# A change to a kernel

A Trainium2 kernel in Tile for eight cores. Each change is traced through the code before it is run; then its result is given, and at the end why.

## The inputs

From the reference program:

~~~python
kernel_name = 'mk_decoder_postln_d1_seqx_r8_268561'
~~~

The reference program's inputs, by name, type and shape, before any split over the cores:

~~~text
x: bfloat16 [16, 128, 256]
ctx_2048: bfloat16 [16, 128, 256]
L0_attn_Wq: bfloat16 [256, 256]
L0_attn_bq: bfloat16 [256]
L0_attn_Wk: bfloat16 [64, 256]
L0_attn_bk: bfloat16 [64]
L0_attn_Wv: bfloat16 [64, 256]
L0_attn_bv: bfloat16 [64]
L0_attn_Wo: bfloat16 [256, 256]
L0_attn_bo: bfloat16 [256]
L0_attn_q_gain: bfloat16 [16]
L0_xattn_time_decay: bfloat16 [256]
L0_xattn_time_first: bfloat16 [256]
L0_ffn_up_weight: bfloat16 [1024, 256]
L0_ffn_down_weight: bfloat16 [256, 1024]
L0_ffn_up_scale: bfloat16 [1024]
L0_ffn_down_scale: bfloat16 [256]
L0_ffn_output_scale: bfloat16 [1]
~~~

## The kernel

This version passes the check below.

~~~python
import numpy as np
import ml_dtypes
from concourse import mybir
from concourse.replica_groups import get_cc_xor_peer_info
BF = mybir.dt.bfloat16
F32 = mybir.dt.float32
ALU = mybir.AluOpType
ACTF = mybir.ActivationFunctionType
AX = mybir.AxisListType
BIG = -1.0e30
NEG = -1.0e38
BOUND_BITS = 0x41400000
def input_shard_spec():
    s = ("core_a", "core_b", "hbm")
    return {"x": (s, None, None), "ctx_2048": (s, None, None)}
def _consts():
    bf = ml_dtypes.bfloat16
    p = np.arange(128)
    inv = 1.0 / 10000.0 ** (np.arange(0, 16, 2, dtype=np.float32) / 16)
    fr = np.outer(p.astype(np.float32), inv).astype(np.float32)
    cos, sin = np.cos(fr), np.sin(fr)
    rope = np.zeros((128, 2, 20, 16), np.float32)
    rope[:, 0, :, :8] = cos[:, None]
    rope[:, 0, :, 8:] = cos[:, None]
    rope[:, 1, :, :8] = sin[:, None]
    rope[:, 1, :, 8:] = -sin[:, None]
    rope[:, :, 16:20] *= 4.0
    r = np.arange(64)
    im = np.zeros((128, 128), np.float32)
    im[:, 0:64] = (p[:, None] % 64) == r[None]
    im[:, 64:128] = np.where((p[:, None] % 64) > r[None], BIG, 0.0)
    sel = np.zeros((8, 12, 128), np.float32)
    for pp in range(2):
        for gp in range(2):
            sel[pp * 4 + 2 * gp, pp * 2 + gp, 0:64] = 1.0
            sel[pp * 4 + 2 * gp + 1, pp * 2 + gp, 64:128] = 1.0
        for g in range(4):
            sel[pp * 4 + g, 4 + pp * 4 + g, :] = 1.0
    cen = np.zeros((128, 2, 256), np.float32)
    for t in range(2):
        cen[p, t, t * 128 + p] = 1.0
    cen -= 1.0 / 256
    return {
        "cen": cen.reshape(128, 512).astype(bf),
        "im": im.astype(bf),
        "rope": rope.reshape(128, 640).astype(bf),
        "sel": sel.reshape(8, 1536).astype(bf),
    }
def kernel(tc, ins, outs):
    nc = tc.nc
    out = outs[0]
    cst = {k: nc.inline_tensor(v, name="c_" + k) for k, v in _consts().items()}
    V, S, G, T = nc.vector, nc.scalar, nc.gpsimd, nc.tensor
    ld, la, lg = nc.sync.dma_start, nc.scalar.dma_start, nc.gpsimd.dma_start
    inp = {k: v[:] for k, v in ins.items()}
    with tc.sbuf_pool(name="cp", bufs=1) as cp, tc.sbuf_pool(name="wk", bufs=2) as wk, \
            tc.psum_pool(name="ps", bufs=2) as ps, tc.manual_schedule():
        im = cp.tile([128, 128], BF, name="im")
        idt = cp.tile([128, 128], BF, name="idt")
        ident = idt[:]
        xt = cp.tile([128, 2, 256], BF, name="xt")
        ct = cp.tile([128, 2, 256], BF, name="ct")
        wq = cp.tile([128, 2, 256], BF, name="wq")
        wkv = cp.tile([128, 256], BF, name="wkv")
        wo = cp.tile([128, 2, 256], BF, name="wo")
        up = cp.tile([128, 8, 256], BF, name="up")
        dn = cp.tile([128, 2, 1024], BF, name="dn")
        rope = cp.tile([128, 2, 20, 16], BF, name="rope")
        sel = cp.tile([128, 12, 128], BF, name="sel")
        brow = cp.tile([128, 384], BF, name="brow")
        bcol = cp.tile([128, 2], BF, name="bcol")
        bot = cp.tile([128, 2, 128], BF, name="bot")
        rows = cp.tile([4, 128], BF, name="rows")
        gain = cp.tile([128, 16], BF, name="gain")
        usb = cp.tile([128, 1024], BF, name="usb")
        dsb = cp.tile([128, 256], BF, name="dsb")
        osb = cp.tile([128, 1], BF, name="osb")
        cen = cp.tile([128, 2, 256], BF, name="cen")
        chk = cp.tile([1, 272], BF, name="chk")
        big = cp.tile([1, 1], F32, name="big")
        tk = [cp.tile([128, 1088], BF, name=f"tk{b}") for b in range(2)]
        warm = cp.tile([128, 512], BF, name="warm")
        V.memset(warm[:], 0.0)
        V.memset(brow[:], 0.0)
        def spin(n, cols=512):
            pw = ps.tile([128, 512], F32, tag="sc", name="pw")
            for i in range(n):
                T.matmul(pw[:, 0:cols], lhsT=warm[:, 0:128], rhs=warm[:, 0:cols], start=True, stop=True)
        spin(4)
        lg(out=wkv[64:128, :], in_=inp["L0_attn_Wv"])
        G.memset(ident, 0.0)
        G.affine_select(out=ident, in_=ident, compare_op=ALU.not_equal, fill=1.0, base=0, pattern=[[-1, 128]],
                        channel_multiplier=1)
        ld(out=xt[:], in_=inp["x"].rearrange("b p d -> p b d"))
        la(out=wq[:], in_=inp["L0_attn_Wq"].rearrange("(t p) d -> p t d", p=128))
        ld(out=wkv[0:64, :], in_=inp["L0_attn_Wk"])
        la(out=chk[:, 16:272], in_=inp["L0_xattn_time_first"].unsqueeze(0))
        S.preload_act_table_set("natural_log_exp_and_others")
        lg(out=brow[0:1, 0:256], in_=inp["L0_attn_bq"].unsqueeze(0))
        lg(out=brow[0:1, 256:320], in_=inp["L0_attn_bk"].unsqueeze(0))
        lg(out=brow[0:1, 320:384], in_=inp["L0_attn_bv"].unsqueeze(0))
        ld(out=rope[:].rearrange("p a h d -> p (a h d)"), in_=cst["rope"][:])
        ld(out=gain[:], in_=inp["L0_attn_q_gain"].partition_broadcast(128))
        ld(out=im[:], in_=cst["im"][:])
        ld(out=up[:, 0:4], in_=inp["L0_ffn_up_weight"].rearrange("(t p) d -> p t d", p=128)[:, 0:4])
        ld(out=wo[:], in_=inp["L0_attn_Wo"].rearrange("(t p) d -> p t d", p=128))
        ld(out=cen[:].rearrange("p t d -> p (t d)"), in_=cst["cen"][:])
        ld(out=rows[0:2, :], in_=inp["L0_xattn_time_decay"].rearrange("(a p) -> a p", p=128))
        ld(out=rows[2:4, :], in_=inp["L0_xattn_time_first"].rearrange("(a p) -> a p", p=128))
        ld(out=bcol[:], in_=inp["L0_attn_bo"].rearrange("(t p) -> p t", p=128))
        ld(out=up[:, 4:8], in_=inp["L0_ffn_up_weight"].rearrange("(t p) d -> p t d", p=128)[:, 4:8])
        ld(out=usb[:], in_=inp["L0_ffn_up_scale"].partition_broadcast(128))
        ld(out=dn[:], in_=inp["L0_ffn_down_weight"].rearrange("(t p) d -> p t d", p=128))
        ld(out=ct[:], in_=inp["ctx_2048"].rearrange("b p d -> p b d"))
        ld(out=dsb[:], in_=inp["L0_ffn_down_scale"].partition_broadcast(128))
        ld(out=osb[:], in_=inp["L0_ffn_output_scale"].partition_broadcast(128))
        ones = cp.tile([128, 128], BF, name="ones")
        V.memset(ones[:], 1.0)
        eps = cp.tile([128, 2], F32, name="eps")
        V.memset(eps[:, 0:1], 16 * 1.1920929e-07)
        V.memset(eps[:, 1:2], 1e-5)
        nm = [cp.tile([128, 2, 128], BF, name=f"nm{b}") for b in range(2)]
        ka = [cp.tile([128, 4, 64], BF, name=f"ka{b}") for b in range(2)]
        kb = [cp.tile([128, 4, 128], BF, name=f"kb{b}") for b in range(2)]
        va = [cp.tile([128, 2, 2, 17], BF, name=f"va{b}") for b in range(2)]
        vb = [cp.tile([128, 4, 17], BF, name=f"vb{b}") for b in range(2)]
        for b in range(2):
            V.memset(tk[b][:, 512:1088], 0.0)
            V.memset(kb[b][64:128, :, 0:64], 0.0)
            V.memset(va[b][:], 0.0)
            V.memset(va[b][0:64, :, 0, 16:17], 1.0)
            V.memset(va[b][64:128, :, 1, 16:17], 1.0)
            V.memset(vb[b][:, :, 16:17], 1.0)
        every = [cp.tile([128, 8, 256], BF, name=f"every{b}") for b in range(2)]
        def clear(eng, h, a, n):
            eng.memset(every[h][:].bitcast(F32)[:, a:a + n, :], 0.0)
        clear(V, 0, 1, 5)
        xT = [cp.tile([128, 2, 192], BF, name=f"xT{b}") for b in range(2)]
        wT = cp.tile([128, 2, 384], BF, name="wT")
        for b in range(2):
            pt = ps.tile([128, 2, 128], BF, tag="tp", name="pt")
            for t in range(2):
                T.transpose(pt[:, t, :], xt[:, b, t * 128:(t + 1) * 128], ident)
            V.tensor_copy(out=xT[b][:, :, 64:192], in_=pt[:])
            V.tensor_copy(out=xT[b][:, :, 0:64], in_=pt[:, :, 0:64])
        for t in range(2):
            pt = ps.tile([128, 384], BF, tag=("sc", "st")[t], name="pt")
            for e in range(2):
                T.transpose(pt[:, e * 128:(e + 1) * 128], wq[:, e, t * 128:(t + 1) * 128], ident)
            T.transpose(pt[:, 256:384], wkv[:, t * 128:(t + 1) * 128], ident)
            (V.tensor_copy if t else S.copy)(out=wT[:, t, :], in_=pt[:])
        def spread_bo():
            G.tensor_copy(out=bot[:], in_=bcol[:].unsqueeze(2).to_broadcast([128, 2, 128]))
        def mask_rows(b):
            for c in range(2):
                G.tensor_copy(out=tk[b][:, c * 512:c * 512 + 512].rearrange("p (j x) -> p j x", x=128)[:, :, 64:128],
                              in_=im[:, c * 64:64 + c * 64].unsqueeze(1).to_broadcast([128, 4, 64]))
        wdec = cp.tile([128, 2, 130], F32, name="wdec")
        exq = [cp.tile([128, 2, 130], BF, name=f"exq{b}") for b in range(2)]
        evq = [cp.tile([128, 2, 130], BF, name=f"evq{b}") for b in range(2)]
        G.memset(wdec[:], 0.0)
        for b in range(2):
            G.memset(exq[b][:], 0.0)
            G.memset(evq[b][:], 0.0)
        V.tensor_copy(out=chk[:, 0:16], in_=gain[0:1, :])
        V.tensor_reduce(out=big[:], in_=chk[:], axis=AX.X, op=ALU.max, apply_absolute_value=True)
        for c, eng in enumerate((V, G)):
            eng.tensor_mul(out=rope[:, c, 0:16, :], in0=rope[:, c, 0:16, :],
                           in1=gain[:].unsqueeze(2).to_broadcast([128, 16, 16]))
        mask_rows(0)
        qkb = [cp.tile([128, 20, 16], BF, name=f"qkb{b}") for b in range(2)]
        pqs = []
        def project():
            pqs.clear()
            for b in range(2):
                pq = ps.tile([128, 320], F32, tag="acc", name="pq")
                T.matmul(pq[:], lhsT=xT[b][:, 0, 64:192], rhs=wT[:, 0, 0:320], start=True, stop=False)
                T.matmul(pq[:], lhsT=xT[b][:, 1, 64:192], rhs=wT[:, 1, 0:320], start=False, stop=False)
                T.matmul(pq[:], lhsT=ones[:], rhs=brow[:, 0:320], start=False, stop=True)
                pqs.append(pq)
        def project_v():
            pv = ps.tile([128, 2, 2, 64], F32, tag="st", name="pv")
            for b in range(2):
                for h, lo in enumerate((64, 0)):
                    for t in range(2):
                        T.matmul(pv[:, b, h, :], lhsT=xT[b][:, t, lo:lo + 128], rhs=wT[:, t, 320:384], start=(t == 0), stop=False)
                    T.matmul(pv[:, b, h, :], lhsT=ones[:], rhs=brow[:, 320:384], start=False, stop=True)
            pqs.append(pv)
        def head_norm(b):
            pq = pqs[b]
            sq = wk.tile([128, 320], F32, name="sq")
            ss = wk.tile([128, 20], F32, name="ss")
            rr = wk.tile([128, 20], F32, name="rr")
            t1 = wk.tile([128, 20, 16], BF, name="t1")
            t2 = wk.tile([128, 20, 16], BF, name="t2")
            S.activation(out=sq[:], in_=pq[:], func=ACTF.Square)
            yield
            S.copy(out=qkb[b][:].rearrange("p h d -> p (h d)"), in_=pq[:])
            yield
            G.tensor_mul(out=t2[:, :, 0:8], in0=qkb[b][:, :, 8:16], in1=rope[:, 1, :, 0:8])
            yield
            V.tensor_reduce(out=ss[:], in_=sq[:].rearrange("p (h d) -> p h d", d=16), axis=AX.X, op=ALU.add)
            yield
            V.tensor_mul(out=t1[:], in0=qkb[b][:], in1=rope[:, 0])
            yield
            (G if b else V).tensor_mul(out=t2[:, :, 8:16], in0=qkb[b][:, :, 0:8], in1=rope[:, 1, :, 8:16])
            yield
            S.activation(out=rr[:], in_=ss[:], func=ACTF.Ln, bias=eps[:, 0:1])
            yield
            S.activation(out=rr[:], in_=rr[:], func=ACTF.Exp, scale=-0.5)
            yield
            V.tensor_add(out=t1[:], in0=t1[:], in1=t2[:])
            yield
            for part in ("kq" if b else "qk"):
                if part == "k":
                    V.tensor_mul(
                        out=tk[b][:, 512:1088].rearrange("p (g x) -> p g x", x=144)[:, :, 0:16],
                        in0=t1[:, 16:20, :],
                        in1=rr[:, 16:20].unsqueeze(2).to_broadcast([128, 4, 16]))
                else:
                    V.tensor_mul(
                        out=tk[b][:, 0:512].rearrange("p (j x) -> p j x", j=4)[:, :, 0:64]
                            .rearrange("p j (g d) -> p g j d", g=4),
                        in0=t1[:, 0:16, :].rearrange("p (g j) d -> p g j d", g=4),
                        in1=rr[:, 0:16].rearrange("p (g j) -> p g j", g=4).unsqueeze(3).to_broadcast([128, 4, 4, 16]))
                yield
        def v_copy(b):
            pv = pqs[2]
            cpy = S.copy
            cpy(out=vb[b][:, :, 0:16], in_=pv[:, b, 0].rearrange("p (g d) -> p g d", d=16))
            for i in range(2):
                cpy(out=va[b][i * 64:(i + 1) * 64, :, i, 0:16],
                    in_=pv[i * 64:(i + 1) * 64, b, 1].rearrange("p (a i d) -> p a i d", i=2, d=16)[:, :, i, :])
        qT = [cp.tile([128, 2, 4, 64], BF, name=f"qT{b}") for b in range(2)]
        pks = {}
        def k_transpose(b):
            pk = ps.tile([128, 4, 128], BF, tag="tp", name="pk")
            for g in range(4):
                T.transpose(pk[:, g, :], tk[b][:, 512 + g * 128:640 + g * 128], ident)
            (V.tensor_copy if b else S.copy)(out=ka[b][:], in_=pk[:, :, 0:64])
            pks[b] = pk
        def k_spread():
            S.copy(out=kb[0][:, :, 64:128], in_=pks[0][:, :, 64:128])
            V.tensor_copy(out=kb[0][0:64, :, 0:64], in_=ka[0][0:64, :, :])
        def q_transpose(b):
            pj = ps.tile([128, 4, 128], BF, tag="tp", name="pj")
            for j in range(4):
                T.transpose(pj[:, j, :], tk[b][:, j * 128:(j + 1) * 128], ident)
            V.tensor_copy(out=qT[b][:].rearrange("p c j q -> p j c q"), in_=pj[:].rearrange("p j (c q) -> p j c q", c=2))
            if b:
                V.tensor_copy(out=kb[b][:, :, 64:128], in_=pks[b][:, :, 64:128])
                V.tensor_copy(out=kb[b][0:64, :, 0:64], in_=ka[b][0:64, :, :])
        def layernorm(src, dst, early):
            st = wk.tile([128, 6], F32, tag="st6", name="st")
            mv = wk.tile([128, 2], F32, tag="mv", name="mv")
            rs = wk.tile([128, 2], F32, tag="rs", name="rs")
            V.bn_stats(out=st[:], in_=src)
            V.bn_aggr(out=mv[:], in_=st[:])
            yield
            S.activation(out=rs[:, 0:1], in_=mv[:, 1:2], func=ACTF.Ln, bias=eps[:, 1:2])
            if early:
                off = wk.tile([128, 256], F32, tag="off", name="off")
                V.tensor_scalar_sub(out=off[:], in0=src, scalar1=mv[:, 0:1])
            yield
            S.activation(out=rs[:, 1:2], in_=rs[:, 0:1], func=ACTF.Exp, scale=-0.5)
            yield
            if early:
                V.tensor_scalar_mul(out=dst, in0=off[:], scalar1=rs[:, 1:2])
            else:
                V.tensor_scalar(out=dst, in0=src, scalar1=mv[:, 0:1], scalar2=rs[:, 1:2],
                                op0=ALU.subtract, op1=ALU.mult)
        x1 = [cp.tile([128, 256], BF, name=f"x1{b}") for b in range(2)]
        woT = cp.tile([128, 2, 256], BF, name="woT")
        def attention(b):
            pa_ = ps.tile([128, 2, 4, 64], F32, tag="sc", name="pa_")
            for p in range(2):
                T.matmul(pa_[:, p], lhsT=qT[b][:, 0, 2 * p:2 * p + 2, :], rhs=ka[b][:], start=True, stop=True)
            V.tensor_reduce(out=nm[b][:, 0, 0:8].rearrange("p (a g) -> p a g", a=2), in_=pa_[:], axis=AX.X,
                            op=ALU.max, negate=True)
            yield
            pb0 = ps.tile([128, 4, 128], F32, tag="sc", name="pb0")
            T.matmul(pb0[:], lhsT=qT[b][:, 1, 0:2, :], rhs=kb[b][:], start=True, stop=True)
            V.tensor_reduce(out=nm[b][:, 1, 0:4], in_=pb0[:], axis=AX.X, op=ALU.max, negate=True)
            yield
            for part in ("sc", "st"):
                if part == "st":
                    pst = ps.tile([128, 2, 4, 64], F32, tag="st", name="pst")
                    for gp in range(2):
                        T.matmul(pst[:, gp], lhsT=ka[b][:, 2 * gp:2 * gp + 2, :], rhs=qT[b][:, 0],
                                 start=(gp == 0), stop=False)
                else:
                    pb1 = ps.tile([128, 4, 128], F32, tag="sc", name="pb1")
                    T.matmul(pb1[:], lhsT=qT[b][:, 1, 2:4, :], rhs=kb[b][:], start=True, stop=True)
                    V.tensor_reduce(out=nm[b][:, 1, 4:8], in_=pb1[:], axis=AX.X, op=ALU.max, negate=True)
                yield
            pm = ps.tile([128, 128], BF, tag="tp", name="pm")
            mt0 = wk.tile([128, 128], BF, tag="mt0", name="mt0")
            T.transpose(pm[:], nm[b][:, 0, :], ident)
            S.copy(out=mt0[:], in_=pm[:])
            psb = [ps.tile([128, 2, 4, 64], F32, tag="st", name="psb0")]
            for i in range(2):
                T.matmul(psb[0][:, i], lhsT=kb[b][:, i, :], rhs=qT[b][:, 1], start=(i == 0), stop=False)
            for gp in range(2):
                for p in range(2):
                    T.matmul(pst[:, gp, 2 * p:2 * p + 2, :], lhsT=sel[:, p * 2 + gp, :], rhs=mt0[:],
                             start=False, stop=(gp == 1 and p == 1))
            pe = wk.tile([128, 2, 4, 64], BF, tag="pea", name="pe")
            S.activation(out=pe[:], in_=pst[:], func=ACTF.Exp)
            yield
            pm = ps.tile([128, 128], BF, tag="tp", name="pm")
            mt1 = wk.tile([128, 128], BF, tag="mt1", name="mt1")
            T.transpose(pm[:], nm[b][:, 1, :], ident)
            S.copy(out=mt1[:], in_=pm[:])
            yield
            pes = []
            for gp in range(2):
                if gp:
                    psb.append(ps.tile([128, 2, 4, 64], F32, tag="st", name="psb1"))
                    for i in range(2):
                        T.matmul(psb[gp][:, i], lhsT=kb[b][:, 2 * gp + i, :], rhs=qT[b][:, 1], start=(i == 0), stop=False)
                for i in range(2):
                    for p in range(2):
                        T.matmul(psb[gp][:, i, 2 * p:2 * p + 2, :], lhsT=sel[:, 4 + p * 4 + 2 * gp + i, :], rhs=mt1[:],
                                 start=False, stop=(i == 1 and p == 1))
                pb = wk.tile([128, 2, 4, 64], BF, tag=f"peb{gp}", name="pb")
                S.activation(out=pb[:], in_=psb[gp][:], func=ACTF.Exp)
                pes.append(pb)
                yield
            yield from finish_attention(b, pe, pes)
        def finish_attention(b, pe, pes):
            po = ps.tile([128, 2, 2, 4, 17], F32, tag="acc", name="po")
            for gp in range(2):
                for p in range(2):
                    T.matmul(po[:, 0, p, 2 * gp:2 * gp + 2, :], lhsT=pe[:, gp, 2 * p:2 * p + 2, :],
                             rhs=va[b][:, gp], start=True, stop=True)
            for gp in range(2):
                for i in range(2):
                    for p in range(2):
                        T.matmul(po[:, 1, p, 2 * gp + i, :], lhsT=pes[gp][:, i, 2 * p:2 * p + 2, :],
                                 rhs=vb[b][:, 2 * gp + i, :], start=True, stop=True)
            def residual():
                pa = ps.tile([128, 256], F32, tag=("acc", "sc")[b], name="pa")
                for t in range(2):
                    T.matmul(pa[:], lhsT=xT[b][:, t, 64:192], rhs=cen[:, t, :], start=(t == 0), stop=False)
                    T.matmul(pa[:], lhsT=bot[:, t, :], rhs=cen[:, t, :], start=False, stop=False)
                return pa
            yield
            pov = po[:].rearrange("q c p g d -> q (c p g) d")
            rec = wk.tile([128, 16], F32, name="rec")
            V.reciprocal(out=rec[:], in_=pov[:, :, 16])
            on = wk.tile([128, 2, 128], BF, name="on")
            V.tensor_mul(out=on[:].rearrange("q c (h d) -> q (c h) d", d=16), in0=pov[:, :, 0:16],
                         in1=rec[:].unsqueeze(2).to_broadcast([128, 16, 16]))
            pa = residual() if b else None
            yield
            pt = ps.tile([128, 2, 128], BF, tag="tp", name="pt")
            for c in range(2):
                T.transpose(pt[:, :, c * 64:(c + 1) * 64], on[:, c, :], ident)
            oT = wk.tile([128, 2, 128], BF, name="oT")
            V.tensor_copy(out=oT[:], in_=pt[:])
            yield
            pa = pa or residual()
            yield
            T.matmul(pa[:], lhsT=oT[:, 0, :], rhs=woT[:, 0, :], start=False, stop=False)
            T.matmul(pa[:], lhsT=oT[:, 1, :], rhs=woT[:, 1, :], start=False, stop=True)
            yield
            junk = wk.tile([128, 256], BF, tag="junk", name="junk")
            rs = wk.tile([128, 2], F32, tag="rsw", name="rs")
            S.activation(out=junk[:], in_=pa[:], func=ACTF.Square, accum_out=rs[:, 0:1])
            S.activation(out=rs[:, 1:2], in_=rs[:, 0:1], func=ACTF.Ln, scale=1.0 / 256, bias=eps[:, 1:2])
            yield
            S.activation(out=rs[:, 1:2], in_=rs[:, 1:2], func=ACTF.Exp, scale=-0.5)
            yield
            if b:
                S.activation(out=x1[b][:], in_=pa[:], func=ACTF.Identity, scale=rs[:, 1:2])
            else:
                V.tensor_scalar_mul(out=x1[b][:], in0=pa[:], scalar1=rs[:, 1:2])
            yield
        def bounded_attention(b):
            es = []
            for part in range(3):
                pst = ps.tile([128, 2, 4, 64], F32, tag=("sc", "sc", "st")[part], name="pst")
                for i in range(2):
                    if part == 0:
                        T.matmul(pst[:, i], lhsT=ka[b][:, 2 * i:2 * i + 2, :], rhs=qT[b][:, 0], start=True, stop=True)
                    else:
                        T.matmul(pst[:, i], lhsT=kb[b][:, 2 * part - 2 + i, :], rhs=qT[b][:, 1], start=True, stop=True)
                pe = wk.tile([128, 2, 4, 64], BF, tag=f"fpe{part}", name="pe")
                S.activation(out=pe[:], in_=pst[:], func=ACTF.Exp)
                es.append(pe)
                yield
            yield from finish_attention(b, es[0], es[1:])
        upT = cp.tile([128, 2, 8, 128], BF, name="upT")
        dnT = cp.tile([128, 8, 256], BF, name="dnT")
        dsc = cp.tile([128, 256], BF, name="dsc")
        def prep_up(pieces):
            for t, hh in pieces:
                pt = ps.tile([128, 4, 128], BF, tag="st", name="pt")
                for i in range(4):
                    T.transpose(pt[:, i, :], up[:, hh * 4 + i, t * 128:(t + 1) * 128], ident)
                yield
                sl = upT[:, t, hh * 4:hh * 4 + 4, :]
                S.activation(out=sl, in_=pt[:], func=ACTF.Sign)
                yield
                G.tensor_mul(out=sl, in0=sl, in1=usb[:, hh * 512:hh * 512 + 512].rearrange("p (a b) -> p a b", a=4))
                yield
        DN_ON_DVE = ((2, 0), (3, 1))
        def prep_dn():
            pts = []
            def turn(hh):
                pt = ps.tile([128, 2, 256], BF, tag="sc" if hh == 3 else "st", name="pt")
                for i in range(2):
                    for t in range(2):
                        h = hh * 2 + i
                        T.transpose(pt[:, i, t * 128:(t + 1) * 128], dn[:, t, h * 128:(h + 1) * 128], ident)
                pts.append(pt)
            def sign(hh, i, n):
                S.activation(out=dnT[:, hh * 2 + i:hh * 2 + i + n, :], in_=pts[hh][:, i:i + n, :], func=ACTF.Sign)
            def scale(hh, i=0, n=2):
                sl = dnT[:, hh * 2 + i:hh * 2 + i + n, :]
                (V if (hh, i) in DN_ON_DVE else G).tensor_mul(out=sl, in0=sl, in1=dsc[:].unsqueeze(1).to_broadcast([128, n, 256]))
            turn(0)
            yield
            sign(0, 0, 2)
            yield
            turn(1)
            yield
            scale(0)
            yield
            sign(1, 0, 1)
            yield
            turn(2)
            yield
            turn(3)
            yield
            sign(1, 1, 1)
            yield
            scale(1)
            yield
            sign(2, 0, 2)
            yield
            scale(2)
            yield
            for i in range(2):
                sign(3, i, 1)
                yield
                scale(3, i, 1)
                yield
        ctT2 = cp.tile([128, 2, 2, 128], BF, name="ctT2")
        ctT = [ctT2[:, b] for b in range(2)]
        cols = cp.tile([128, 4], F32, name="cols")
        edec = cp.tile([128, 2], F32, name="edec")
        ccp = cp.tile([128, 2], F32, name="ccp")
        ccn = cp.tile([128, 2], F32, name="ccn")
        wneg = cp.tile([128, 2, 128], F32, name="wneg")
        unr = cp.tile([128, 2], F32, name="unr")
        fdec = cp.tile([128, 2], F32, name="fdec")
        def prep_ct():
            pt = ps.tile([128, 2, 2, 128], BF, tag="sc", name="pt")
            for b in range(2):
                for t in range(2):
                    T.transpose(pt[:, b, t, :], ct[:, b, t * 128:(t + 1) * 128], ident)
            V.tensor_copy(out=ctT2[:], in_=pt[:])
        def scale_dn():
            G.tensor_mul(out=dsc[:], in0=dsb[:], in1=osb[:].to_broadcast([128, 256]))
        def prep_decay():
            pt = ps.tile([128, 4], BF, tag="tp", name="pt")
            T.transpose(pt[:], rows[:], ident[0:4, 0:4])
            S.copy(out=cols[:], in_=pt[:])
            S.activation(out=edec[:], in_=cols[:, 0:2], func=ACTF.Exp)
            G.tensor_sub(out=ccp[:], in0=edec[:], in1=cols[:, 2:4])
            G.tensor_sub(out=ccn[:], in0=cols[:, 2:4], in1=edec[:])
            for t in range(2):
                G.tensor_scalar(out=wneg[:, t, :], in0=wneg[:, t, :], scalar1=edec[:, t:t + 1], scalar2=-1.0,
                                op0=ALU.add, op1=ALU.mult)
                G.memset(wneg[:, t, 127:128], NEG)
        def bounded_decay():
            pt = ps.tile([128, 4], BF, tag="sc", name="pt")
            T.transpose(pt[:], rows[:], ident[0:4, 0:4])
            S.activation(out=edec[:], in_=pt[:, 0:2], func=ACTF.Exp)
            S.mul(out=unr[:], in_=pt[:, 2:4], mul=-1.0)
        def spread_decay():
            S.activation(out=fdec[:], in_=edec[:], func=ACTF.Exp, scale=-1.0)
            for t in range(2):
                G.tensor_scalar_add(out=wdec[:, t, 1:129], in0=wdec[:, t, 1:129], scalar1=fdec[:, t:t + 1])
        wop = cp.tile([128, 2, 2, 128], BF, name="wop")
        def permute_wo():
            for e in range(2):
                for a in range(2):
                    G.tensor_copy(out=wop[:, e, :, a * 64:a * 64 + 64].rearrange("p x (g d) -> p x g d", g=4),
                                  in_=wo[:, e, :].rearrange("p (g a x d) -> p a x g d", g=4, a=2, x=2)[:, a])
        def prep_wo():
            pt = ps.tile([128, 2, 256], F32, tag="acc", name="pt")
            for jj in range(2):
                for e in range(2):
                    T.matmul(pt[:, jj, :], lhsT=wop[:, e, jj, :], rhs=cen[:, e, :], start=(e == 0), stop=(e == 1))
            yield
            V.tensor_copy(out=woT[:], in_=pt[:])
            yield
        x2 = [cp.tile([128, 256], BF, name=f"x2{b}") for b in range(2)]
        z = [cp.tile([128, 257], F32, name=f"z{b}") for b in range(2)]
        ab = [cp.tile([128, 2, 258], BF, name=f"ab{b}") for b in range(2)]
        def shifted_setup():
            V.memset(sel[:], 0.0)
            lg(out=sel[0:8].rearrange("p a k -> p (a k)"), in_=cst["sel"][:])
            G.memset(wneg[:], 0.0)
            for b in range(2):
                V.memset(nm[b][:], 0.0)
                G.memset(z[b][:, 0:1], NEG)
                G.memset(ab[b][:, :, 0:2], 0.0)
        def wkv_layer(b):
            vT = ctT[b].rearrange("p t s -> p (t s)")
            pt = ps.tile([128, 256], BF, tag="tp", name="pt")
            for t in range(2):
                T.transpose(pt[:, t * 128:(t + 1) * 128], x1[b][:, t * 128:(t + 1) * 128], ident)
            V.tensor_tensor_scan(out=z[b][:, 1:257], data0=pt[:], data1=wneg[:].rearrange("p t s -> p (t s)"),
                                 initial=NEG, op0=ALU.max, op1=ALU.add)
            d1 = wk.tile([128, 256], F32, name="d1")
            V.tensor_sub(out=d1[:], in0=z[b][:, 0:256], in1=pt[:])
            yield
            m1 = wk.tile([128, 2, 256], F32, name="m1")
            m2 = wk.tile([128, 2, 256], F32, name="m2")
            V.tensor_scalar_min(out=m1[:, 0, :], in0=d1[:], scalar1=0.0)
            V.tensor_scalar(out=m1[:, 1, :], in0=d1[:], scalar1=0.0, scalar2=-1.0, op0=ALU.max, op1=ALU.mult)
            ex = wk.tile([128, 2, 256], BF, name="ex")
            ey = wk.tile([128, 2, 256], BF, name="ey")
            for t in range(2):
                sl = slice(t * 128, (t + 1) * 128)
                S.activation(out=m2[:, 0, sl], in_=d1[:, sl], func=ACTF.Relu, bias=ccn[:, t:t + 1], scale=-1.0)
            S.activation(out=ex[:], in_=m1[:], func=ACTF.Exp)
            yield
            for t in range(2):
                sl = slice(t * 128, (t + 1) * 128)
                S.activation(out=m2[:, 1, sl], in_=d1[:, sl], func=ACTF.Relu, bias=ccp[:, t:t + 1])
            S.activation(out=ey[:], in_=m2[:], func=ACTF.Exp, scale=-1.0)
            ev = wk.tile([128, 256], BF, name="ev")
            ew = wk.tile([128, 256], BF, name="ew")
            V.tensor_tensor_scan(out=ab[b][:, 0, 2:258], data0=ex[:, 0, :], data1=ex[:, 1, :], initial=0.0,
                                 op0=ALU.mult, op1=ALU.add)
            V.tensor_mul(out=ev[:], in0=ex[:, 1, :], in1=vT)
            V.tensor_tensor_scan(out=ab[b][:, 1, 2:258], data0=ex[:, 0, :], data1=ev[:], initial=0.0,
                                 op0=ALU.mult, op1=ALU.add)
            G.tensor_mul(out=ew[:], in0=ey[:, 1, :], in1=vT)
            yield
            nd = wk.tile([128, 2, 256], BF, name="nd")
            rc = wk.tile([128, 256], F32, name="rc")
            rb = wk.tile([128, 256], BF, name="rb")
            V.tensor_mul(out=nd[:, 0, :], in0=ab[b][:, 0, 1:257], in1=ey[:, 0, :])
            V.tensor_add(out=nd[:, 0, :], in0=nd[:, 0, :], in1=ey[:, 1, :])
            S.activation(out=rc[:], in_=nd[:, 0, :], func=ACTF.Ln)
            S.activation(out=rb[:], in_=rc[:], func=ACTF.Exp, scale=-1.0)
            V.tensor_mul(out=nd[:, 1, :], in0=ab[b][:, 1, 1:257], in1=ey[:, 0, :])
            V.tensor_add(out=nd[:, 1, :], in0=nd[:, 1, :], in1=ew[:])
            pa = ps.tile([128, 256], F32, tag="acc", name="pa")
            T.matmul(pa[:], lhsT=ident, rhs=x1[b][:], start=True, stop=False)
            yield
            y = wk.tile([128, 256], BF, name="y")
            V.tensor_mul(out=y[:], in0=nd[:, 1, :], in1=rb[:])
            for t in range(2):
                T.matmul(pa[:, t * 128:(t + 1) * 128], lhsT=y[:, t * 128:(t + 1) * 128], rhs=ident,
                         start=False, stop=(t == 1))
            yield
            yield from layernorm(pa[:], x2[b][:], False)
            yield
        st2 = [cp.tile([128, 2, 2, 130], BF, name=f"st2{b}") for b in range(2)]
        def bounded_wkv(b):
            pt = ps.tile([128, 2, 128], BF, tag="tp", name="pt")
            for t in range(2):
                T.transpose(pt[:, t, :], x1[b][:, t * 128:(t + 1) * 128], ident)
            ek = wk.tile([128, 2, 128], BF, tag="ek", name="ek")
            ev = wk.tile([128, 2, 128], BF, tag="evf", name="ev")
            for t in range(2):
                S.activation(out=exq[b][:, t, 1:129], in_=pt[:, t, :], func=ACTF.Exp, bias=unr[:, t:t + 1])
                if t == 0:
                    yield
            pa = ps.tile([128, 256], F32, tag="acc", name="pa")
            T.matmul(pa[:], lhsT=ident, rhs=x1[b][:], start=True, stop=False)
            if b:
                G.tensor_mul(out=evq[b][:, :, 1:129], in0=exq[b][:, :, 1:129], in1=ctT[b])
            yield
            S.activation(out=ek[:], in_=pt[:], func=ACTF.Exp)
            G.tensor_mul(out=ev[:], in0=ek[:], in1=ctT[b])
            yield
            flat = wdec[:].rearrange("p t s -> p (t s)")
            for t in range(2):
                V.tensor_tensor_scan(out=st2[b][:, 0, t], data0=wdec[:, t], data1=exq[b][:, t], initial=0.0,
                                     op0=ALU.mult, op1=ALU.add)
            yield
            if not b:
                V.tensor_mul(out=evq[b][:, :, 1:129], in0=exq[b][:, :, 1:129], in1=ctT[b])
            yield
            den = wk.tile([128, 2, 128], BF, tag="den", name="den")
            num = wk.tile([128, 2, 128], BF, tag="num", name="num")
            rc = wk.tile([128, 2, 128], F32, tag="frc", name="rc")
            rb = wk.tile([128, 2, 128], BF, tag="frb", name="rb")
            V.tensor_add(out=den[:], in0=st2[b][:, 0, :, 0:128], in1=ek[:])
            S.activation(out=rc[:], in_=den[:], func=ACTF.Ln)
            yield
            S.activation(out=rb[:], in_=rc[:], func=ACTF.Exp, scale=-1.0)
            yield
            V.tensor_tensor_scan(out=st2[b][:, 1].rearrange("p t s -> p (t s)"), data0=flat,
                                 data1=evq[b][:].rearrange("p t s -> p (t s)"), initial=0.0, op0=ALU.mult, op1=ALU.add)
            yield
            V.tensor_add(out=num[:], in0=st2[b][:, 1, :, 0:128], in1=ev[:])
            yield
            y = wk.tile([128, 2, 128], BF, tag="fy", name="y")
            V.tensor_mul(out=y[:], in0=num[:], in1=rb[:])
            yield
            for t in range(2):
                T.matmul(pa[:], lhsT=y[:, t, :], rhs=cen[:, t, :], start=False, stop=(t == 1))
            yield
            junk = wk.tile([128, 256], BF, tag="junk", name="junk")
            rs = wk.tile([128, 2], F32, tag="rsw", name="rs")
            S.activation(out=junk[:], in_=pa[:], func=ACTF.Square, accum_out=rs[:, 0:1])
            S.activation(out=rs[:, 1:2], in_=rs[:, 0:1], func=ACTF.Ln, scale=1.0 / 256, bias=eps[:, 1:2])
            yield
            S.activation(out=rs[:, 1:2], in_=rs[:, 1:2], func=ACTF.Exp, scale=-0.5)
            yield
            if b:
                V.tensor_scalar_mul(out=x2[b][:], in0=pa[:], scalar1=rs[:, 1:2])
            else:
                S.activation(out=x2[b][:], in_=pa[:], func=ACTF.Identity, scale=rs[:, 1:2])
            yield
        mine = [cp.tile([128, 256], BF, name=f"mine{b}") for b in range(2)]
        def ffn_layer(b):
            pt = ps.tile([128, 2, 128], BF, tag="tp", name="pt")
            for t in range(2):
                T.transpose(pt[:, t, :], x2[b][:, t * 128:(t + 1) * 128], ident)
            xT2 = wk.tile([128, 2, 128], BF, name="xT2")
            V.tensor_copy(out=xT2[:], in_=pt[:])
            pa = ps.tile([128, 256], F32, tag="acc", name="pa")
            T.matmul(pa[:], lhsT=ident, rhs=x2[b][:], start=True, stop=False)
            yield
            hd = wk.tile([128, 8, 128], BF, name="hd")
            for c in range(4):
                ph = ps.tile([128, 2, 128], F32, tag="tp" if c == 2 and not b else ("sc", "st")[c % 2], name="ph")
                for i in range(2):
                    h = c * 2 + i
                    T.matmul(ph[:, i, :], lhsT=upT[:, 0, h, :], rhs=xT2[:, 0, :], start=True, stop=False)
                    T.matmul(ph[:, i, :], lhsT=upT[:, 1, h, :], rhs=xT2[:, 1, :], start=False, stop=True)
                if c in ((0, 1), (1, 3))[b]:
                    V.tensor_scalar_max(out=hd[:, 2 * c:2 * c + 2, :], in0=ph[:], scalar1=0.0)
                else:
                    S.activation(out=hd[:, 2 * c:2 * c + 2, :], in_=ph[:], func=ACTF.Relu)
                yield
            for h in range(8):
                T.matmul(pa[:], lhsT=hd[:, h, :], rhs=dnT[:, h, :], start=False, stop=(h == 7))
                if h == 4:
                    yield
            yield
            yield from layernorm(pa[:], mine[b][:], b)
            yield
        def emit(order, gens, once):
            for name in order.split():
                if name in ("pu", "pd"):
                    for _ in range(3):
                        next(gens[name], None)
                elif name in ("Pu", "Pd"):
                    next(gens[name.lower()], None)
                elif name[0] == "s":
                    spin(int(name[1:]))
                elif name in once:
                    once.pop(name)()
                else:
                    next(gens[name], None)
            assert not once
        def rest(order, attn, wkv_, decay, spread):
            gens = {"pu": prep_up(((1, 0), (0, 1), (1, 1))), "pd": prep_dn(), "wo": prep_wo()}
            for b in range(2):
                gens.update({f"a{b}": attn(b), f"w{b}": wkv_(b), f"f{b}": ffn_layer(b)})
            emit(order, gens, {"k1": lambda: k_transpose(1), "q1": lambda: q_transpose(1), "dc": decay, "dd": spread, "ct": prep_ct,
                               "me": lambda: clear(G, 1, 6, 2), "xs": scale_dn})
            assert all(next(g, 0) == 0 for g in gens.values())
        flags = []
        def load_flag():
            flags.append(nc.values_load(big[:].bitcast(mybir.dt.int32), min_val=0, max_val=0x7fffffff))
        project()
        project_v()
        emit("""
            z1 hn0 hn0 hn1 vl hn0 hn0 hn0 hn0 hn0 hn0 z2 hn1 v0 v1 s2 Pu Pu hn0 hn1 hn0 hn0 hn1 hn1 hn1 m1 wp cb Pu q0 hn1 k0 hn1 hn1 kz hn1 hn1
        """, {"hn0": head_norm(0), "hn1": head_norm(1), "pu": prep_up(((0, 0),))},
            {"v0": lambda: v_copy(0), "v1": lambda: v_copy(1), "k0": lambda: k_transpose(0),
             "kz": k_spread, "q0": lambda: q_transpose(0), "wp": permute_wo, "m1": lambda: mask_rows(1), "cb": spread_bo, "vl": load_flag,
            "z1": lambda: clear(G, 0, 6, 2), "z2": lambda: clear(G, 1, 1, 5)})
        with tc.If(flags[0] < BOUND_BITS, preferred_fallthrough_block=True) as cmp:
            rest("""
                Pu a0 a0 a0 k1 q1 wo Pu dc a1 a0 wo a0 Pu dd a1 a1 ct Pu Pu a0 a0 a0 Pu xs a1 Pu Pd a0 a0 a1 Pu Pd a0 a1 Pu w0 a1 a1 w0 w0 s4 a1 a1 Pd w0 w0 w0 a1 w0 w0
                Pd me Pd w1 w1 w1 w0 w0 w0 w1 Pd Pd s4 w0 w0 w1 w1 w0 w1 w1 w1 w1 Pd Pd Pd f0 w1 Pd Pd f0 f0 Pd w1 w1 f0 Pd w1 Pd f0 f0 f1 f0 f1 f0 f1 f0 f1 f0 f1 f0 f1 f1 f1 f1 f1 f1
            """, bounded_attention, bounded_wkv, bounded_decay, spread_decay)
        with cmp.Else():
            shifted_setup()
            rest("""
                wo wo
pu pu pu k1 q1 me xs dc dd ct a0 a0 a0 a0 a0 a0 a0 a0 a0 a0 a0 a0 a0 a0 a0 a0 a0
                a0 a1 a1 a1 a1 a1 a1 a1 a1 a1 a1 a1 a1 a1 a1 a1 a1 a1 a1
                w0 w0 w0 w0 w0 w0 w0 w0 w0 w0 w0 pd pd pd pd pd pd pd w1 w1 w1 w1 w1 w1 w1 w1 w1 w1 w1
                f0 f0 f0 f0 f0 f0 f0 f0 f0 f0 f0 f0 f0 f1 f1 f1 f1 f1 f1 f1 f1 f1 f1 f1 f1 f1
            """, attention, wkv_layer, prep_decay, lambda: None)
        with tc.collective(replica_groups=[list(range(8))], shared_outs=[every[0][:], every[1][:]], sems=2) as cc_:
            cc_.wait_entry_barrier(synchronizes=[])
            for h in range(2):
                for arm in tc.SwitchCoreId([mybir.EngineType.Pool], n=128):
                    rank = arm.logical % 8
                    base = arm.logical - rank
                    if rank:
                        to = get_cc_xor_peer_info(arm.logical, rank, node_id_4=arm.node_id_4)
                        cc_.remote_dma(every[h][:, rank, :], mine[h][:], remote_sem=cc_.sems[h], pid=to.peer_pid,
                                       routing_id=to.peer_routing_id, dma_engine_mask=to.peer_dma_mask)
                    else:
                        total = sum(bin(get_cc_xor_peer_info(base + r, r, node_id_4=arm.node_id_4).peer_dma_mask).count("1")
                                    for r in range(1, 8))
                        cc_.wait_inc(cc_.sems[h], total, acquire=[every[h][:, 1:, :]])
        view = out[:].rearrange("(r b) p d -> b p r d", b=2)
        for h in range(2):
            nc.sync.dma_start(out=view[h, :, 0, :], in_=mine[h][:])
            nc.sync.dma_start(out=view[h, :, 1:5, :], in_=every[h][:, 1:5, :])
            nc.scalar.dma_start(out=view[h, :, 5:8, :], in_=every[h][:, 5:8, :])
~~~

## The check

Each version is built for the chip and then run in the instruction-level simulator with its race detector on. The run must end, and the outputs must be finite and agree with the reference within bounds. A version can fail by a data race, a semaphore race, a deadlock, NaN or inf, wrong values, a read of memory that it has not written, or a refusal by the build. The simulator fills memory that was never written with NaN and refuses most reads of bytes that still belong to an earlier tile. Tile gives a tile its slot at its first write; tiles of one tag take their slots in the order in which the code first writes them, while other ready work may be reordered; a deadlock over slots is found when the kernel is built.

## Change 1, to the kernel above

~~~diff
--- before.py
+++ after.py
@@ -123,9 +123,11 @@
         ka = [cp.tile([128, 4, 64], BF, name=f"ka{b}") for b in range(2)]
         kb = [cp.tile([128, 4, 128], BF, name=f"kb{b}") for b in range(2)]
         va = [cp.tile([128, 2, 2, 17], BF, name=f"va{b}") for b in range(2)]
+        half = cp.tile([128, 1], F32, name="half")
         vb = [cp.tile([128, 4, 17], BF, name=f"vb{b}") for b in range(2)]
         for b in range(2):
             V.memset(tk[b][:, 512:1088], 0.0)
+            V.memset(half[:], -0.5)
             V.memset(kb[b][64:128, :, 0:64], 0.0)
             V.memset(va[b][:], 0.0)
             V.memset(va[b][0:64, :, 0, 16:17], 1.0)
@@ -257,14 +259,18 @@
             V.bn_stats(out=st[:], in_=src)
             V.bn_aggr(out=mv[:], in_=st[:])
             yield
-            S.activation(out=rs[:, 0:1], in_=mv[:, 1:2], func=ACTF.Ln, bias=eps[:, 1:2])
             if early:
+                G.scalar_tensor_tensor(out=rs[:, 1:2], in0=mv[:, 1:2], scalar=1e-5, in1=half[:], op0=ALU.add, op1=ALU.pow)
+            else:
+                S.activation(out=rs[:, 0:1], in_=mv[:, 1:2], func=ACTF.Ln, bias=eps[:, 1:2])
+            if 0:
                 off = wk.tile([128, 256], F32, tag="off", name="off")
                 V.tensor_scalar_sub(out=off[:], in0=src, scalar1=mv[:, 0:1])
             yield
-            S.activation(out=rs[:, 1:2], in_=rs[:, 0:1], func=ACTF.Exp, scale=-0.5)
-            yield
-            if early:
+            if not early:
+                S.activation(out=rs[:, 1:2], in_=rs[:, 0:1], func=ACTF.Exp, scale=-0.5)
+            yield
+            if 0:
                 V.tensor_scalar_mul(out=dst, in0=off[:], scalar1=rs[:, 1:2])
             else:
                 V.tensor_scalar(out=dst, in0=src, scalar1=mv[:, 0:1], scalar2=rs[:, 1:2],
~~~

### Trace

1. Hunks in order.
   - Hunk 1 adds `half`, a [128,1] fp32 tile in `cp` (bufs=1), filled by `V.memset(half[:], -0.5)` inside `for b in range(2)`.
   - Hunk 2a, in `layernorm`: for `early`, the ScalarE Ln gives way to `G.scalar_tensor_tensor` into `rs[:, 1:2]`. The `off` tile and its subtraction sit under `if 0`.
   - Hunk 2b: the ScalarE Exp runs only for not `early`. The two-step finish sits under `if 0`, so every call uses the fused `V.tensor_scalar`.

2. Who takes the early path? `wkv_layer` calls `layernorm(pa[:], x2[b][:], False)` and `ffn_layer` calls `layernorm(pa[:], mine[b][:], b)`. So b=0 keeps Ln then Exp, and only `ffn_layer(1)` takes the new instruction. That holds in both arms of `tc.If`, since both use `ffn_layer`.

3. Is `half` written before it is read? The memset is traced at b=0 and again at b=1, both -0.5 on VectorE. Both come before `project()` and before the `tc.If`, so all 128 partitions hold -0.5 at the read. The repeated write is a tracked same-tile write with the same value. The name `half` is used by no other tile, and the closure finds it in `kernel`.

4. Values. The instruction forms (in0 op0 scalar) op1 in1, which is (var + 1e-5) ** (-0.5). The old path gave exp(-0.5 * ln(var + 1e-5)), with `eps[:, 1:2]` at 1e-5, which is the same number. Could the operand order be reversed, giving (-0.5) ** x and thus NaN? With in0 and the scalar consumed first and `in1` second, the base is var + 1e-5. A variance from `bn_aggr` is nonnegative, so the base is at least about 1e-5 and the result at most about 316, which is finite.

5. Operands. `mv[:, 1:2]`, `half[:]` and `rs[:, 1:2]` are all SBUF, fp32, [128,1], starting at partition 0. The source `pa` is PSUM, but GpSimd never receives it; `V.bn_stats` reads it. The rule that GpSimd cannot touch PSUM is therefore kept. Does GpSimd take this operation with `pow`? The Trainium skill does not say that it is refused, nor that it is accepted. The NCC_IBIR297 start-partition comparison is met, as all inputs start at partition 0. This stays the one open build question.

6. Ordering.
   - `V.bn_aggr` writes `mv`, then GpSimd reads it: a cross-engine dependency through a pool tile, for which the semaphore is generated.
   - GpSimd writes `rs[:, 1:2]`, then VectorE reads it as `scalar2`: likewise tracked.
   - GpSimd's cores serve their own 16 partitions, and the new instruction reads nothing that another core wrote, since `mv` and `half` both come from VectorE.

7. Is `rs[:, 0:1]` now unwritten and read? For `early`, the Ln that wrote it is gone, but its only reader was the Exp, which is skipped as well. The finish reads `mv[:, 0:1]` and `rs[:, 1:2]`, both written. For b=0, `rs[:, 0:1]` is written by Ln and read by Exp, as before.

8. The fused finish. `V.tensor_scalar(out=dst, in0=src, scalar1=mv[:, 0:1], scalar2=rs[:, 1:2], op0=ALU.subtract, op1=ALU.mult)` has one PSUM tensor input and two fp32 pointer scalars of one dtype. VectorE may take one tensor from PSUM. It is the same form that b=0 uses, writing bf16 `mine[1]` in SBUF. `pa` is now held until this last read, where `off` formerly ended its use earlier. No later "acc" tile is wanted in either order string once f1 reaches its layernorm, so no slot wait closes a cycle.

9. Generator counts. The old body yields after bn_aggr, after Ln and after Exp: three. The new one yields after bn_aggr, after the middle block and after the conditional Exp: three for both values of `early`. `assert all(next(g, 0) == 0 ...)` meets generators of unchanged length.

10. Output. `mine[1]` is still fully written before `cc_.remote_dma(every[h][:, rank, :], mine[h][:], ...)` at h=1, through the same tile. The wait totals and `every` are untouched. Space: `half` adds a small slot, and dropping `off` frees two 1 KiB buffers per partition.

11. Weighing. No race, unwritten read or wrong value appears. The riskiest new access is the GpSimd read of `mv[:, 1:2]` with `half`, closed by `V.memset(half[:], -0.5)` and the tracked `V.bn_aggr`. What remains is a possible build refusal of `pow` in this form on GpSimd, which no printed line supports. The forecast is a pass.

Verdict before the run: it passes the check (chance of passing: 70 in 100).

### Result

The version was refused by the build.

~~~text
ValueError: I-729: Engine Pool is invalid for TensorScalarPtr instruction. Must be DVE. A scalar_tensor_tensor runs only on the Vector engine (DVE), and the compiler refuses the program. Use nc.vector.scalar_tensor_tensor
~~~

## Trying a fix

Step 5 asked whether GpSimd takes this operation and left it open; the message answers it. I-729 refuses Engine Pool for the instruction built from `G.scalar_tensor_tensor(out=rs[:, 1:2], in0=mv[:, 1:2], scalar=1e-5, in1=half[:], op0=ALU.add, op1=ALU.pow)`, the line that hunk 2 added to `layernorm`. The message objects to the form on that engine and names neither `pow` nor an operand. It is the only `scalar_tensor_tensor` printed, so no second place needs mending. A repair that keeps the work on GpSimd has to supply (var + 1e-5) ** (-0.5) in a form that GpSimd accepts. `half` is [128,1] and so can serve as a per-partition scalar. `prep_decay` already issues `G.tensor_scalar` with one pointer scalar and one immediate. Taking that form keeps the work on GpSimd, where the change put it, and leaves VectorE's order alone; the message's own suggestion would move it.

~~~diff
--- before.py
+++ after.py
@@ -261,5 +261,5 @@
             yield
             if early:
-                G.scalar_tensor_tensor(out=rs[:, 1:2], in0=mv[:, 1:2], scalar=1e-5, in1=half[:], op0=ALU.add, op1=ALU.pow)
+                G.tensor_scalar(out=rs[:, 1:2], in0=mv[:, 1:2], scalar1=1e-5, scalar2=half[:], op0=ALU.add, op1=ALU.pow)
             else:
                 S.activation(out=rs[:, 0:1], in_=mv[:, 1:2], func=ACTF.Ln, bias=eps[:, 1:2])
~~~

The refused form is gone, and `G.tensor_scalar` with a mixed immediate and pointer scalar is already built in `prep_decay`. The value, the operands, the yields and the cross-engine dependencies stay as they were, and no space is added. What the first refusal may have hidden is a second one, of `ALU.pow` on GpSimd or of the pointer in the second scalar's place. No line of the kernel before the change uses either on GpSimd, so that is the main risk; a pass is still likelier. Chance of passing: 80 in 100.

The patched version was refused by the build.

~~~text
AssertionError: tensor_scalar on nc.gpsimd: op0=add and op1=pow must each be one of bypass, add, subtract, mult, max, min, is_equal, is_gt, is_ge, is_le, is_lt, the Pool engine's TENSOR_SCALAR op set (neuron-cc: NCC_IXCG966 "Instruction engine check failed (Pool)"; a bit-vector op pair is a Vector-engine-only form there, NCC_IBIR766). not_equal and the bit-vector ops run on nc.vector.tensor_scalar; divide, pow, mod and abs_max on neither engine's tensor_scalar
~~~

### A second try, on top of the first

The first fault is gone: I-729 no longer appears. Another now shows. The message is about the patched `G.tensor_scalar(... op0=ALU.add, op1=ALU.pow)`: `op0=add` is in the Pool set that it lists, `op1=pow` is not, and it adds that `pow` is on neither engine's `tensor_scalar`. So moving the line to `nc.vector.tensor_scalar` would not help, and the fault is the pairing of `pow` with a scalar form. A repair has to add 1e-5 in an allowed operation and raise to -0.5 outside `tensor_scalar`. `half` is already a tensor of -0.5, so `G.tensor_tensor` can take it as `in1`. The sum can rest in `rs[:, 0:1]`, which the early path left unused. Both instructions stay on GpSimd, as the change intended.

~~~diff
--- before.py
+++ after.py
@@ -261,5 +261,6 @@
             yield
             if early:
-                G.tensor_scalar(out=rs[:, 1:2], in0=mv[:, 1:2], scalar1=1e-5, scalar2=half[:], op0=ALU.add, op1=ALU.pow)
+                G.tensor_scalar_add(out=rs[:, 0:1], in0=mv[:, 1:2], scalar1=1e-5)
+                G.tensor_tensor(out=rs[:, 1:2], in0=rs[:, 0:1], in1=half[:], op=ALU.pow)
             else:
                 S.activation(out=rs[:, 0:1], in_=mv[:, 1:2], func=ACTF.Ln, bias=eps[:, 1:2])
~~~

The add is in the listed Pool set, and `pow` leaves `tensor_scalar`. The second instruction reads `rs[:, 0:1]` after the first wrote it, a tracked dependency whose partitions each core wrote itself. Inputs are fp32 in SBUF at partition 0, the base is at least about 1e-5, and no yield or slot is added. The open risk is that `pow` is refused in GpSimd's `tensor_tensor` too, since the message lists only the scalar form; that keeps the chance moderate. Chance of passing: 77 in 100.

The patched version passed the check.

The run confirms that the build accepts `G.tensor_scalar_add` followed by `G.tensor_tensor` with `ALU.pow`, and that the values agree in the simulator; the patched version was not run on a chip. The patch cures the fault for the check and keeps the work on GpSimd. It gives up only the single instruction, since GpSimd now issues two.

## Why change 1 failed

An instruction form is tied to the engines that may issue it, whatever ALU operations it carries: by the first refusal, `scalar_tensor_tensor` belongs to the Vector engine alone. The second fault has its own rule, from the second refusal: GpSimd's `tensor_scalar` takes only a listed set of operations, and `pow` is refused in that form on both engines. Before the change, `layernorm` took its logarithm and exponential on ScalarE and its fused scalar arithmetic on VectorE, so neither rule came into play. What the patched version shows is that `pow` with a tensor exponent is accepted on GpSimd.

On a chip. The build refuses this version, so no program exists and nothing reaches a chip.

The trace in hindsight. Step 5 reached the right place and stopped short. It asked "Does GpSimd take this operation with `pow`?" and left "the one open build question". Step 11 then set the refusal aside as something "which no printed line supports", so the want of a printed rule was counted towards a pass.

The question was also blurred: it did not separate the instruction form from the operation `pow`. The patched version keeps `pow` on GpSimd, so the first refusal was of the form. The first try shows that the pair matters too, since `pow` was refused in `tensor_scalar`.

The printed kernel gave a hint, though no rule: its GpSimd arithmetic uses `tensor_mul`, `tensor_sub`, `tensor_scalar`, `tensor_scalar_add` and `tensor_copy`, and never `scalar_tensor_tensor`. The compiler check cited as met in that step, NCC_IBIR297, compares start partitions and does not settle which engine may issue the form.

Step 10 is right that `off` had two 1 KiB buffers: 256 fp32 values in `wk` with `bufs=2`. Steps 4, 7 and 9 also hold against the code.

To carry over. When a change moves arithmetic to GpSimd through an instruction form that the kernel never issued there, check the form's engine first, and then whether that form takes the ALU operation on that engine: `scalar_tensor_tensor` is Vector-only, and `pow` is refused in `tensor_scalar`, by the build's messages. Leave such an open question as a risk of refusal.
